# Transformer layer: low-rank feed-forward, causal attention, second feed-forward, with layer norms

A Trainium2 kernel in raw Bass for eight cores, and a series of changes to it. Each change is traced through the code, then its result is given.

Each of eight cores handles one batch entry, with `x` resident in SBUF as four chunks of 512 tokens by eight feature tiles. Python records one instruction list per engine: `Queue.do` adds an increment of that engine's semaphore and returns a token, `need` records a wait for tokens and skips `None`, and each `Landing` counts its own DMAs. `stream(F1, NCH)` runs the first feed-forward, then a loop over eight head pairs runs scores, exponentials and value products, while the generators `window` and `window7` fill spare PE time with projections, norms and output tiles. `stream(F2, NCH)` runs the second feed-forward and stores the result. The eight banks of `ps` are shared through `bank_free`, and reused SBUF regions through lists such as `st_free`, `qk_free` and `vslot_free`.

## The inputs

The reference program's inputs, by name, type and shape, before any split over the cores:

~~~text
L0_attn_x: float32 [8, 2048, 1024]
L0_attn_Q_w: float32 [16, 1024, 64]
L0_attn_Q_b: float32 [16, 64]
L0_attn_K_w: float32 [16, 1024, 64]
L0_attn_K_b: float32 [16, 64]
L0_attn_V_w: float32 [16, 1024, 64]
L0_attn_V_b: float32 [16, 64]
L0_attn_O_w: float32 [16, 64, 1024]
L0_attn_O_b: float32 [1024]
L0_ffn_U1: float32 [1024, 256]
L0_ffn_V1: float32 [256, 4096]
L0_ffn_b1: float32 [4096]
L0_ffn_U2: float32 [4096, 256]
L0_ffn_V2: float32 [256, 1024]
L0_ffn_b2: float32 [1024]
~~~

## The kernel

This version passes the check below. Parts that the changes do not touch are left out, as marked.

~~~python
import collections
import itertools
import numpy as np
import ml_dtypes
import concourse.bass as bass
import concourse.mybir as mybir
from concourse.bass_utils import run_bass_kernel_spmd
F32 = mybir.dt.float32
BF16 = mybir.dt.bfloat16
AF = mybir.ActivationFunctionType
OP = mybir.AluOpType
AX = mybir.AxisListType
S = 2048
D = 1024
NM = D // 128
NP = 8
RK = 256
DF = 4096
NF = DF // 128
TC = 512
NCH = S // TC
EPS = 1e-5
KB = 1024
C_B1, C_B2, C_QB, C_KB, C_OB, NCOL = 0, 32, 40, 48, 56, 64
class Queue:
    def __init__(self, nc, name):
        self.sem = nc.alloc_semaphore("q_" + name)
        self.name = name
        self.n = 0
        self.items = []
        self.passed = {}
    def need(self, *tokens):
        for t in tokens:
            if t is None:
                continue
            if isinstance(t, list):
                self.need(*t)
                continue
            sem, val = t
            if self.passed.get(id(sem), 0) >= val:
                continue
            self.passed[id(sem)] = val
            self.items.append(lambda e, sem=sem, val=val: e.wait_ge(sem, val))
    def do(self, fn):
        self.n += 1
        self.items.append(lambda e, fn=fn: fn(e).then_inc(self.sem, 1))
        return (self.sem, self.n)
    def run(self, fn):
        self.items.append(fn)
    def drained(self):
        return (self.sem, self.n)
    def play(self, e):
        for f in self.items:
            f(e)
class Landing:
    def __init__(self, nc, name):
        self.sem = nc.alloc_semaphore("d_" + name)
        self.n = 0
    def load(self, q, out, src):
        self.n += 16
        q.items.append(lambda e, out=out, src=src: e.dma_start(out, src).then_inc(self.sem, 16))
        return (self.sem, self.n)
def build_nc(debug=()):
    nc = bass.Bass("TRN2", target_bir_lowering=False, dynamic_dma_scratch_size=2048)
    def dram(name, shape, dt=F32, kind="ExternalInput"):
        return nc.dram_tensor(name, shape, dt, kind=kind).ap()
# ... lines 67 to 87 left out
    PE, ACT, DVE, POOL, SP = (Queue(nc, n) for n in ("pe", "act", "dve", "pool", "sp"))
    pos = [2176]
    def region(size):
        o = pos[0]
        pos[0] += size
        assert pos[0] <= 229344, pos[0]
        return o
    def at(name, shape, dt, off):
        return nc.alloc_sbuf_tensor_at(name, [128] + shape, dt, offset=off)
    R_X, R_YB, R_AT = region(64 * KB), region(32 * KB), region(32 * KB)
    R_V, R_QK, R_PT, R_W = region(24 * KB), region(24 * KB), region(8 * KB), region(16 * KB)
    R_SQ, R_RS, R_VAR = region(8 * KB), region(4 * KB), region(4 * KB)
    R_C = region(5 * KB)
# ... lines 101 to 127 left out
    ps = nc.alloc_psum_tensor("ps", [128, 8, 512], F32)
# ... lines 129 to 133 left out
    def load_x(c, i):
        t_x[c][i] = ld_x[c][i].load(SP, x[:, c, 2 * i:2 * i + 2, :], d_x[c, :, 2 * i:2 * i + 2, :])
    t_eps = POOL.do(lambda e: e.memset(epsc, EPS))
    def ln_cast(c, i, xb, x_ready, free=None, q=DVE):
        q.need(x_ready, free)
        return q.do(lambda e: e.tensor_copy(xb[:, 2 * i:2 * i + 2, :], x[:, c, 2 * i:2 * i + 2, :]))
# ... lines 140 to 145 left out
    def ln_sum(b, tiles, ready):
        PE.need(bank_free[b])
        t = None
        for m in range(NM):
            PE.need(ready[m // 2])
            f = lambda e, m=m: e.matmul(ps[:, b, :], ones, tiles[:, m, :], start=(m == 0), stop=(m == NM - 1))
            if m < NM - 1:
                PE.run(f)
            else:
                t = PE.do(f)
        return t
    def ln_var(slot, b1, t1, b2, t2, free):
        return ln_var2(slot, b2, t2, ln_var1(slot, b1, t1, free))
    def ln_var1(slot, b1, t1, free):
        ACT.need(t1, free)
        bank_free[b1] = ACT.do(lambda e: e.activation(rstd[:, slot, :], ps[:, b1, :], AF.Square))
        return bank_free[b1]
    def ln_var2(slot, b2, t2, t_sq):
        DVE.need(t_sq, t2)
        bank_free[b2] = DVE.do(lambda e: e.tensor_tensor(var[:, slot, :], ps[:, b2, :], rstd[:, slot, :], OP.subtract))
        return bank_free[b2]
    def ln_rstd(lo, hi, ready):
        ACT.need(ready, t_eps)
        t = ACT.do(lambda e: e.activation(var[:, lo:hi, :], var[:, lo:hi, :], AF.Ln, bias=epsc))
        ACT.need(t)
        return ACT.do(lambda e: e.activation(rstd[:, lo:hi, :], var[:, lo:hi, :], AF.Exp, scale=-0.5))
# ... lines 172 to 182 left out
    def u1_evict_half(F, c, m, b, tok, t_rstd):
        DVE.need(tok, t_rstd, F["pb_free"][c % 2])
        t = DVE.do(lambda e: e.tensor_tensor(F["pb"][:, c % 2, m, :], ps[:, b, :], rstd[:, 0, :], OP.mult))
        bank_free[b] = t
        F["t_pb"].setdefault(c, []).append(t)
        F["rstd0_free"] = t
    def u1_chunk(F, c, banks, xb, ready):
        return [u1_half(F, c, m, banks[m], xb, ready) for m in range(2)]
    def u1_evict(F, c, banks, toks, t_rstd):
        for m in range(2):
            u1_evict_half(F, c, m, banks[m], toks[m], t_rstd)
# ... lines 194 to 241 left out
    def new_ffn(**kw):
        F = dict(t_pb={}, t_gelu={}, t_u2={}, t_qm={}, pb_free=[None, None], qm_free=[None, None],
                 rstd0_free=None, t_xin={})
        F.update(kw)
        return F
# ... lines 247 to 250 left out
    NST = 6
# ... lines 252 to 262 left out
    st_n = [0]
    def stage(src):
        i = st_n[0] % NST
        st_n[0] += 1
        SP.need(st_free[i])
        return i, ld_st[i].load(SP, stg[:, i, :], src)
# ... lines 269 to 275 left out
    def load_v1u2(j):
        w_in["v1", j] = stage(d_v1[j].rearrange("p a f -> p (a f)"))
        w_in["u2", j] = stage(d_u2[j].rearrange("p c r -> p (c r)"))
# ... lines 279 to 287 left out
    def load_v2():
        for r in range(2):
            w_in["v2", r] = stage(d_v2[r])
# ... lines 291 to 368 left out
    def keep_mean(c, b, tok):
        DVE.need(tok, st_free[5] if c >= 2 else None)
        t_mu[c] = DVE.do(lambda e: e.tensor_copy(mu[c], ps[:, b, :]))
        bank_free[b] = [bank_free[b], t_mu[c]]
    L = {"sqf": sq_free, ("c", 0): cast0}
# ... lines 374 to 386 left out
    def ln1_prep(c, i):
        t = ln_cast(c, i, yb[:, c], t_x[c][i])
        L.setdefault(("c", c), []).append(t)
        L.setdefault(("s", c), []).append(ln_square(DVE, i, yb[:, c], t, L.get("sq1f"), sq1))
# ... lines 391 to 396 left out
    def x_center(c, m):
        DVE.need(t_mu[c], L["c", c][m // 2])
        F1["t_xin"][c, m] = DVE.do(lambda e: e.tensor_tensor(
            x[:, c, m, :], x[:, c, m, :], mu[c], OP.subtract))
# ... lines 401 to 414 left out
            def square():
                L.setdefault(("s2", c), []).append(ln_square(ACT, m // 2, x[:, c], t, L["sqf"], sq))
# ... lines 417 to 420 left out
    def ln2_stat(c, b):
        L["sqf"] = t = ln_sum(b, sq, L["s2", c])
        DVE.need(t, L.get("rstd1_free"))
        bank_free[b] = L["v2", c] = DVE.do(lambda e: e.tensor_copy(var[:, 1, :], ps[:, b, :]))
# ... lines 425 to 444 left out
    def put(c, s, fn, *args):
        extra.setdefault(NF * c + s, []).append(lambda: fn(*args))
# ... lines 447 to 496 left out
    def keep_weights():
        SP.need(F1["t_v1"], F1["t_u2w"], F1["t_u1"], F1["t_v2r"])
        t_sc.extend([ld_sc[0].load(SP, s_v1, v1b[:, :, :, :]), ld_sc[1].load(SP, s_u2, u2b[:, :, :]),
                     ld_sc[2].load(SP, s_u1, u1b[:, :, :]), ld_sc[3].load(SP, s_v2, v2r[:, :, :])])
    put(1, 9, keep_weights)
    V = [at(f"V{i}", [16, 2, 192], BF16, R_V + 12 * KB * i) for i in range(2)]
    QZ = [at(f"QZ{i}", [2, S], BF16, R_QK + 12 * KB * i) for i in range(2)]
    KM = [at(f"KM{i}", [S], BF16, R_QK + 12 * KB * i + 8 * KB) for i in range(2)]
# ... lines 505 to 510 left out
    LR = [at("LR0", [TC], F32, R_RS + 2 * KB), at("LR1", [TC], F32, R_VAR + 2 * KB)]
# ... lines 512 to 526 left out
    agenda = []
    def soon(ns, fn):
        agenda.append((now[0] + ns, fn))
    def run_due(upto=None):
        t = now[0] if upto is None else upto
        for a in [a for a in agenda if a[0] <= t]:
            agenda.remove(a)
            a[1]()
    def main_bank():
        ab_n[0] += 1
        return 6 + ab_n[0] % 2
    def side_bank():
        return 6 + (ab_n[0] + 1) % 2
    def w_load(i, src, free=None):
        SP.need(w_stage_free[i], free)
        return ld_w[i].load(SP, wst[:, i], src)
    def w_cast(i, t_ld, dst, free):
        POOL.need(t_ld, free)
        w_stage_free[i] = POOL.do(lambda e: e.tensor_copy(dst, wst[:, i]))
        return w_stage_free[i]
    def qk_proj(p, which, ch, q=DVE, b=None):
        s = (p + 1) % 2
        b = main_bank() if b is None else b
        PE.need(t_w["qk"[which], p], t_yb[ch], bank_free[b])
        t = None
        for k in range(NM):
            f = lambda e, k=k: e.matmul(ps[:, b, :], wqk[:, which, k, :], yb[:, ch, k, :],
                                        start=(k == 0), stop=(k == NM - 1))
            if k < NM - 1:
                PE.run(f)
                yield 1
            else:
                t = PE.do(f)
        if ch == NCH - 1:
            wq_free[which] = t
        if p == 0:
            n = nsqb_n[0] % 3
            nsqb_n[0] += 1
        else:
            n = 4 * which + ch
        nsq, nfree = (nsq_b, nsqb_free) if p == 0 else (nsq_a, nsq_free)
        csl = slice(TC * ch, TC * (ch + 1))
        q.need(t, qk_free[s], t_cols)
        if p == 0 and which == 1:
            q.need(L["mud", 0 if ch < 2 else 1])
        toks = []
        if which == 0:
            for h in range(2):
                r = slice(64 * h, 64 * h + 64)
                toks.append(DVE.do(lambda e, r=r, h=h: e.tensor_scalar(
                    QZ[s][r, h, csl], ps[r, b, :], cols[r, C_QB + p:C_QB + p + 1], None, OP.add)))
        elif q is ACT:
            toks.append(ACT.do(lambda e: e.activation(
                KM[s][:, csl], ps[:, b, :], AF.Identity, bias=cols[:, C_KB + p:C_KB + p + 1])))
        else:
            toks.append(DVE.do(lambda e: e.tensor_scalar(
                KM[s][:, csl], ps[:, b, :], cols[:, C_KB + p:C_KB + p + 1], None, OP.add)))
        bank_free[b] = toks[-1]
        t_QK.setdefault(p, []).extend(toks)
        t_QK[p, which, ch] = toks
        def squares():
            DVE.need(toks, nfree[n] if p or nfree[n] else st_free[3])
            if which == 0:
                for h in range(2):
                    r = slice(64 * h, 64 * h + 64)
                    tn = DVE.do(lambda e, r=r, h=h: e.tensor_tensor(
                        nsq[r, n, :], QZ[s][r, h, csl], QZ[s][r, h, csl], OP.mult))
            else:
                tn = DVE.do(lambda e: e.tensor_tensor(nsq[:, n, :], KM[s][:, csl], KM[s][:, csl], OP.mult))
            L["n", p, which, ch] = (n, tn)
        if p == 0:
            squares()
        else:
            soon(1300, squares)
        yield 1
    def norm(p, which, ch, b=None):
        n, tn = L["n", p, which, ch]
        nsq, nfree = (nsq_b, nsqb_free) if p == 0 else (nsq_a, nsq_free)
        b = side_bank() if b is None else b
        PE.need(tn, bank_free[b])
        t = PE.do(lambda e: e.matmul(ps[:, b, :], blk2, nsq[:, n, :], start=True, stop=True))
        nfree[n] = t
        DVE.need(t)
# ... lines 610 to 623 left out
    def bound_root(p):
        ACT.need(L["b", p])
        t = ACT.do(lambda e: e.activation(ucol[:, 3:4], ucol[:, 2:3], AF.Ln))
        ACT.need(t)
        L["u", p] = ACT.do(lambda e: e.activation(ucol[:, 3:4], ucol[:, 3:4], AF.Exp, scale=0.5))
    def bound_out(p):
        b = side_bank()
        PE.need(L["u", p], bank_free[b], t_cf)
        for h in range(2):
            f = lambda e, h=h: e.matmul(ps[:, b, h:h + 1], sel[:, h, :], ucol[:, 3:4], start=True, stop=True)
            if h == 0:
                PE.run(f)
# ... lines 636 to 656 left out
    def bound0_root(cs):
        v = uc0[:, cs[0]:cs[-1] + 1]
        ACT.need(L["b0", cs[0]])
        t = ACT.do(lambda e: e.activation(v, v, AF.Ln))
        ACT.need(t)
        L["u0", cs[0]] = ACT.do(lambda e: e.activation(v, v, AF.Exp, scale=0.5))
    def bound0_out(cs):
        b, n = side_bank(), len(cs)
        v = uc0[:, cs[0]:cs[-1] + 1]
        PE.need(L["u0", cs[0]], bank_free[b], t_cf)
        for h in range(2):
            f = lambda e, h=h: e.matmul(ps[:, b, n * h:n * h + n], sel[:, h, :], v, start=True, stop=True)
            if h == 0:
                PE.run(f)
# ... lines 671 to 681 left out
    def v_proj(gr, kt0, b=None):
        b = main_bank() if b is None else b
        PE.need(t_w["v", gr], t_yb[kt0 // 4], bank_free[b])
        for kt in (kt0, kt0 + 1):
            o = 256 * (kt - kt0)
            for k in range(NM):
                f = lambda e, k=k, kt=kt, o=o: e.matmul(
                    ps[:, b, o:o + 256], yb[:, kt // 4, k, 128 * (kt % 4):128 * (kt % 4 + 1)],
                    wvb[:, k, :], start=(k == 0), stop=(k == NM - 1))
                if k < NM - 1:
                    PE.run(f)
                    if k % 2:
                        yield 1
                else:
                    t = PE.do(f)
                    if kt == kt0:
                        yield 1
        DVE.need(t, vslot_free[gr % 2], t_vb[0])
        dst = V[gr % 2][:, kt0:kt0 + 2, :, :].rearrange("p t a (h d) -> p (t a) h d", h=3)[:, :, 0:3:2, :]
        td = DVE.do(lambda e: e.tensor_tensor(
            dst, ps[:, b, :].rearrange("p (a h d) -> p a h d", a=4, h=2),
            vbr[:, :].rearrange("p (a h d) -> p a h d", a=4, h=2), OP.add))
        t_V[gr, kt0] = t_V[gr, kt0 + 1] = td
        bank_free[b] = td
        if kt0 == 14:
            wv_free[0] = t
        yield 1
    def norm_mid(p, main, which):
        u = 0
        for _ in main:
            yield 1
            u += 1
            if u == 4:
                for w, ch in which:
                    yield from norm(p, w, ch)
    def go(gen):
        for _ in gen:
            pass
    def wqk_load(p, which):
        L["wl", p, which] = w_load(which, (d_wq if which == 0 else d_wk)[p])
    def wqk_cast(p, which):
        t_w["qk"[which], p] = w_cast(which, L["wl", p, which], wqk[:, which], wq_free[which])
    def wv_load(gr, j):
        L["vl", gr, j] = w_load(j, d_wv[2 * gr + j])
    def wv_cast(gr, j):
        t_w.setdefault(("v", gr), []).append(
            w_cast(j, L["vl", gr, j], wvb[:, :, 128 * j:128 * (j + 1)], wv_free[0]))
    t_vb = [None]
    def vb_load(gr):
        SP.need(L.get(("vbuse", gr - 1)))
        ld_vb.load(SP, vbr[:, 0:256], d_vb[0:1, 256 * gr:256 * (gr + 1)].partition_broadcast(128))
        t_vb[0] = ld_vb.load(SP, vbr[:, 256:512], d_vb[0:1, 256 * gr:256 * (gr + 1)].partition_broadcast(128))
    t_one, t_z = [], []
    def v_ones(i, k=None):
        POOL.need(st_free, L.get(("v1f", i)))
        v = V[i] if k is None else V[i][:, 4 * k:4 * k + 4]
        t_one.append(POOL.do(lambda e: e.memset(v[:, :, :, 64:128], 1.0)))
    def q_zeros(i):
        for h in range(2):
            r = slice(64 - 64 * h, 128 - 64 * h)
            POOL.need(POOL.drained())
            t_z.append(POOL.do(lambda e, h=h, r=r: e.memset(QZ[i][r, h, :], 0.0)))
        POOL.need(POOL.drained())
    first = [(d_wq, 0, wqk[:, 0]), (d_wk, 0, wqk[:, 1]), (d_wv, 0, wvb[:, :, 0:128]), (d_wv, 1, wvb[:, :, 128:256])]
    t_first = {}
    def first_load(n):
        i = n % 3
        SP.need(st_free[i])
        t_first[n] = ld_st[i].load(SP, stg[:, i, :], first[n][0][first[n][1]].rearrange("p a f -> p (a f)"))
    def first_cast(n):
        i = n % 3
        POOL.need(t_first[n], t_sc)
        dst = first[n][2]
        st_free[i] = POOL.do(lambda e: e.tensor_copy(dst, stg[:, i, :].rearrange("p (a f) -> p a f", a=NM)))
        if n < 2:
            t_w["qk"[n], 0] = st_free[i]
        else:
            t_w.setdefault(("v", 0), []).append(st_free[i])
    def first_stage():
        w_stage_free[0] = w_stage_free[1] = L["sq1f"]
        for w in range(2):
            wqk_load(1, w)
# ... lines 764 to 768 left out
    for n in range(4):
        put(2, n, first_cast, n)
        if n == 0:
            put(2, 0, first_load, 3)
    put(2, 4, v_ones, 0)
    put(2, 5, q_zeros, 1)
    put(2, 22, first_stage)
    put(2, 18, lambda: go(qk_proj(0, 0, 0, b=5)))
    put(2, 25, lambda: go(qk_proj(0, 1, 0, b=7)))
    put(2, 27, lambda: go(norm(0, 0, 0, 5)))
    put(2, 28, lambda: go(norm(0, 1, 0, 6)))
    put(2, 29, lambda: go(v_proj(0, 0, 7)))
    put(2, 31, lambda: go(v_proj(0, 2, 5)))
    put(3, 16, lambda: go(qk_proj(0, 0, 1, b=5)))
    put(3, 19, lambda: go(qk_proj(0, 1, 1, b=6)))
    put(3, 21, lambda: go(norm(0, 0, 1, 7)))
    put(3, 23, lambda: go(v_proj(0, 4, 5)))
    put(3, 24, lambda: go(norm(0, 1, 1, 6)))
    put(3, 27, bound0, (0, 1))
    put(3, 31, bound0_root, (0, 1))
    vslot_free = [t_one, t_one]
    stream(F1, NCH)
    POOL.need(F1["t_u2"][127], F1["t_gelu"][127])
    q_zeros(0)
    for b in range(3):
        bank_free[b] = [F1["t_gelu"][g] for g in range(125, 128) if g % 3 == b]
    def bridge():
        yield from v_proj(0, 6)
        for m in range(NM):
            if m == 1:
                yield from bound0_out((0, 1))
            ln2_tile(3, m, main_bank())
            yield 1
            yield 1
        mean_out(3, main_bank())
        L["v1f", 1] = [F1["qm_free"][1], L["mud", 2], L["mud", 3]]
        qk_free[0] = [t_z[2:], F1["qm_free"][1]]
        yield 1
        yield 1
        yield from qk_proj(0, 0, 2)
        if len(L["s2", 3]) < 4:
            run_due(1e12)
        b = main_bank()
        L["sqf"] = t = ln_sum(b, sq, L["s2", 3])
        def root():
# ... lines 814 to 817 left out
            for m in range(NM):
                soon(1500 + 700 * m, lambda m=m: ln2_scale(3, m, DVE, 0))
        for m in range(NM):
            yield 1
        soon(400, root)
        yield from qk_proj(0, 1, 2, ACT)
        yield from norm_mid(0, v_proj(0, 8), [(0, 2)])
        yield from norm_mid(0, v_proj(0, 10), [(1, 2)])
        bound0((2,))
        soon(1500, lambda: bound0_root((2,)))
        while t_yb[3] is None:
            run_due(agenda[0][0])
        yield from qk_proj(0, 0, 3)
        wqk_cast(1, 0)
        if ("u0", 2) not in L:
            run_due(1e12)
        yield from bound0_out((2,))
        yield from qk_proj(0, 1, 3, ACT)
        wqk_cast(1, 1)
        yield from norm_mid(0, v_proj(0, 12), [(0, 3)])
        yield from norm_mid(0, v_proj(0, 14), [(1, 3)])
        bound0((3,))
        soon(1500, lambda: bound0_root((3,)))
        L["vbuse", 0] = t_V[0, 15]
        L["v1f", 1].append(nsqb_free)
        for k in range(4):
            soon(2000 + 3000 * k, lambda k=k: v_ones(1, k))
    ORDER = [(0, 0), (1, 0), (0, 1), (1, 1), (2, 0), (2, 1), (3, 0), (3, 1)]
    ORDER7 = [(0, 0), (0, 1), (1, 0), (1, 1), (2, 0), (2, 1), (3, 0), (3, 1)]
    steps = []
    for p in range(NP):
        for it, (c, h) in enumerate(ORDER7 if p == NP - 1 else ORDER):
            n = 2 * c + 2
            for r in range(n):
                steps.append((p, c, h, r, n, 8 * p + it))
    t_s, t_e, t_av = {}, {}, {}
    LR_free = [L["rstd1_free"], L["rstd1_free"]]
    later = {}
    t_at = {}
    LAG = 3
    def tile_cols(c, kt):
        return max(0, 128 * (kt - 4 * c))
    def qk_step(i):
# ... lines 861 to 870 left out
        for j in range(2):
            kt = 2 * r + j
            f = lambda e, j=j, kt=kt: e.matmul(
                ps[:, 2 * sl + j, lo:TC], KM[s][:, 128 * kt:128 * (kt + 1)],
                QZ[s][:, h, TC * c + lo:TC * (c + 1)], start=True, stop=True)
            if j == 0:
                PE.run(f)
# ... lines 878 to 889 left out
        if r >= n - 2:
            f = 0 if r == n - 2 else 2
            v = pt[:, i % 4, :, :].rearrange("p a (b t) -> p (a b) t", t=128)[:, f:f + 6:5, :]
            POOL.need(t_e[i])
            L["pt", i] = POOL.do(lambda e, v=v: e.tensor_tensor(v, v, mask, OP.mult))
        if r == n - 1 and (i + 1 == len(steps) or steps[i + 1][0] != p):
            L["qkend", p] = t_e[i]
            qk_free[s] = t
    def av_step(i):
# ... lines 899 to 901 left out
        if r == 0:
            PE.need(bank_free[b])
        PE.need(L["pt", i], [t_V[gr, 2 * r + j] for j in range(2)], t_one)
        t = None
        for j in range(2):
            kt = 2 * r + j
            lo = tile_cols(c, kt)
            f = lambda e, kt=kt, lo=lo, j=j: e.matmul(
                ps[:, b, lo:TC], V[gr % 2][:, kt, pr, 64 * h:64 * h + 128], pt[:, i % 4, j, lo:TC],
                start=(kt == 0), stop=(kt == 4 * c + 3), skip_group_check=True)
            if j == 0:
                PE.run(f)
# ... lines 914 to 924 left out
        def invert():
            ACT.need(t_ln)
            tn.append(ACT.do(lambda e: e.activation(LR[q][vr, :], LR[q][vr, :], AF.Exp, scale=-1.0)))
        def multiply():
            DVE.need(tn, t_sc)
            td = DVE.do(lambda e: e.tensor_tensor(attn[vr, c, p, :], ps[vr, b, :], LR[q][vr, :], OP.mult))
            bank_free[b] = td
            LR_free[q] = td
            t_at[p, c, h] = td
        if i + 1 < len(steps) and steps[i + 1][4] == 2:
            invert()
            later.setdefault(i + LAG + 1, []).append(multiply)
        else:
            later.setdefault(i + LAG + 1, []).append(invert)
            later.setdefault(i + LAG + 2, []).append(multiply)
        if i + 1 == len(steps) or steps[i + 1][0] != p:
            if p % 2:
                vslot_free[gr % 2] = [t]
    def bound0_last():
        if ("u0", 3) not in L:
            run_due(1e12)
        yield from bound0_out((3,))
    def window(p):
        gr = p // 2 + 1
        new = p % 2 == 0 and gr < 4
        more = p + 2 < NP
        mains = [(lambda w=w, ch=ch: qk_proj(p + 1, w, ch)) for w in range(2) for ch in range(4)]
        if gr < 4:
            mains += [(lambda kt=kt: v_proj(gr, kt)) for kt in range(8 * (p % 2), 8 * (p % 2) + 8, 2)]
        if p == NP - 2:
            mains += [(lambda: o_tile(*o_most.popleft())) for _ in range(3)]
        after = {}
        if new:
            def new_v():
                vb_load(gr)
                for j in range(2):
                    wv_load(gr, j)
            after[-1] = new_v
            after[3] = lambda: [wv_cast(gr, j) for j in range(2)]
        if more:
            after[4] = lambda: wqk_load(p + 2, 0)
            after[6] = lambda: wqk_cast(p + 2, 0)
            after[8] = lambda: wqk_load(p + 2, 1)
            after[10] = lambda: wqk_cast(p + 2, 1)
        if p == 0:
            yield from bridge()
        if -1 in after:
            after[-1]()
        pend, square_at, bank_at, root_at = list(range(8)), {}, 0.0, None
        def one_norm(n):
            nonlocal root_at, bank_at
            if ("n", p + 1, n // 4, n % 4) not in L:
                run_due(1e12)
            yield from norm(p + 1, n // 4, n % 4)
            bank_at = now[0] + 1300
            if n == 7:
                bound(p + 1)
                root_at = now[0] + 2700
        def small(n, u):
            nonlocal root_at
            if pend and now[0] >= max(bank_at, square_at.get(pend[0], 1e12)) and (u <= 5 or n >= 9):
                yield from one_norm(pend.pop(0))
            elif root_at is not None and ("u", p + 1) not in L and now[0] >= root_at:
                bound_root(p + 1)
                root_at += 1700
            elif root_at is not None and ("u", p + 1) in L and now[0] >= max(root_at, bank_at) and u <= 5:
                root_at = None
                yield from bound_out(p + 1)
        for n, mk in enumerate(mains):
            u = 0
            for _ in mk():
                yield 1
                u += 1
                if p == 0 and n == 0 and u == 7:
                    yield from bound0_last()
                elif u < 8:
                    yield from small(n, u)
            bank_at = now[0] + (2300 if n < 4 else 1500)
            if n < 8:
                square_at[n] = now[0] + (3800 if n < 4 else 2900)
            if n in after:
                after[n]()
        while pend:
            yield from one_norm(pend.pop(0))
        if ("b", p + 1) in L and ("u", p + 1) not in L:
            bound_root(p + 1)
        if p + 1 not in t_nb:
            yield from bound_out(p + 1)
        if gr < 4 and p % 2:
            L["vbuse", gr] = t_V[gr, 15]
    wo = at("wo", [NM, NP, 128], BF16, R_W)
    wos = at("wos", [3, NP, 128], F32, R_V)
    xb3 = [at("xb3a", [NM, TC], BF16, R_QK + 12 * KB), at("xb3b", [NM, TC], BF16, R_V)]
    u1c = at("u1c", [NM, RK], BF16, R_QK + 20 * KB)
# ... lines 1019 to 1023 left out
    hb2 = at("hb2", [4, TC], BF16, R_PT)
    ld_wo = [Landing(nc, f"wo{i}") for i in range(3)]
    F2 = new_ffn(b2=b2h, t_b2=t_b2h, u1=u1c, v1=v1c, u2=u2c, v2=v2c, hb=hb2, pb=pb2, qm=qm2)
    t_wo = [None] * NM
    t_x2 = [[None] * NM for _ in range(NCH)]
    wos_free = [None] * 3
    WO = (2, 3, 4, 5, 6, 7, 0, 1)
    def wo_load(n):
        SP.need(wos_free[n % 3], vslot_free[0])
        L["wo", n] = ld_wo[n % 3].load(SP, wos[:, n % 3], d_wo[WO[n]])
    def wo_cast(n):
        m = WO[n]
        DVE.need(L["wo", n], wv_free[0], w_stage_free, wq_free[m] if m < 2 else None)
        wos_free[n % 3] = t_wo[m] = DVE.do(lambda e: e.tensor_copy(wo[:, m], wos[:, n % 3]))
        if n + 3 < NM:
            wo_load(n + 3)
    def o_tile(c, m, np=NP - 1):
        b = main_bank()
        PE.need(t_wo[m], bank_free[b])
        t = None
        for k in range(np):
            PE.need([t_at[k, c, h] for h in range(2)])
            f = lambda e, k=k: e.matmul(ps[:, b, :], wo[:, m, k, :], attn[:, c, k, :], start=(k == 0), stop=(k == np - 1))
            if k < np - 1:
                PE.run(f)
                yield 1
            else:
                t = PE.do(f)
        DVE.need(t, t_cols)
        t = DVE.do(lambda e: e.scalar_tensor_tensor(
            x[:, c, m, :], ps[:, b, :], cols[:, C_OB + m:C_OB + m + 1], x[:, c, m, :], OP.add, OP.add))
        bank_free[b] = t
        if np == NP:
            t_x2[c][m] = t
        yield 1
    def o_last(c, m, b=None):
        b = side_bank() if b is None else b
        PE.need(t_wo[m], bank_free[b], [t_at[NP - 1, c, h] for h in range(2)])
        t = PE.do(lambda e: e.matmul(ps[:, b, :], wo[:, m, NP - 1, :], attn[:, c, NP - 1, :], start=True, stop=True))
        DVE.need(t)
        t = DVE.do(lambda e: e.tensor_tensor(x[:, c, m, :], ps[:, b, :], x[:, c, m, :], OP.add))
        bank_free[b] = t
        t_x2[c][m] = t
        yield 1
    def ln3_cast(c, i):
        if ("c3", c) not in L:
            L["c3", c], L["s3", c] = [None] * 4, [None] * 4
        t = ln_cast(c, i, xb3[c % 2], t_x2[c][2 * i:2 * i + 2], L.get(("xb3f", c % 2)))
        L["c3", c][i] = t
        L["s3", c][i] = ln_square(POOL, i, xb3[c % 2], t, [nsq_free, L.get("sq3f")], sq)
    ln3_prep = ln3_cast
    def ffn2_weights():
        SP.need(L["ybend"], t_sc)
        F2["t_v1"] = [ld_sc[0].load(SP, v1c[:, :, :, :], s_v1)] * 8
        F2["t_u2w"] = [ld_sc[1].load(SP, u2c[:, :, :], s_u2)] * 8
        SP.need(L["qk6"])
        F2["t_u1"] = ld_sc[2].load(SP, u1c[:, :, :], s_u1)
    o_most = collections.deque((c, m) for c in (0, NCH - 1) for m in WO)
    O_GATE = (9, 17, 29)
    O_END = 2
    def window7():
        full = collections.deque((c, m) for c in range(1, NCH - 1) for m in WO)
        last = collections.deque(WO)
        stage, since, k1, held = 0, 0, {}, collections.deque()
        def last_one():
            nonlocal stage, since
            m = last.popleft()
            assert (0, m) not in o_most
            yield from o_last(0, m)
            if m % 2:
                ln3_cast(0, m // 2)
            if not last:
                stage, since = 1, 0
        while o_most or full or last or held or stage < 6:
            moved = False
            if stage == 1 and since >= 2:
                b1 = main_bank()
                k1["t1"] = ln_sum(b1, xb3[0], L["c3", 0])
                for m in range(NM):
                    yield 1
                k1["t1"] = ln_var1(0, b1, k1["t1"], None)
                stage, since, moved = 2, 0, True
            elif stage == 2 and since >= 2:
                b2 = main_bank()
                t2 = ln_sum(b2, sq, L["s3", 0])
                L["sq3f"] = t2
                for m in range(NM):
                    yield 1
                k1["v"] = ln_var2(0, b2, t2, k1["t1"])
                stage, since, moved = 3, 0, True
            elif stage == 3 and since >= 1:
                L["r3", 0] = ln_rstd(0, 1, k1["v"])
                F2["pb_free"][0] = wos_free
                L["xb3f", 0] = []
                stage, since = 4, 0
            elif stage in (4, 5) and since >= 2:
                b, m = main_bank(), stage - 4
                t = u1_half(F2, 0, m, b, xb3[0], None)
                for _ in range(NM):
                    yield 1
                u1_evict_half(F2, 0, m, b, t, L["r3", 0])
                L["xb3f", 0].append(t)
                stage, since, moved = stage + 1, 1, True
            while held and stage >= 3:
                ln3_cast(1, held.popleft())
            tile = None
            if full and rounds[0] >= O_GATE[full[0][0]]:
                c, m = full.popleft()
                tile = o_tile(c, m, NP)
            elif o_most and (len(o_most) > O_END or rounds[0] >= 40):
                c, m = o_most.popleft()
                tile = o_tile(c, m)
            if tile is not None:
                for u, _ in enumerate(tile):
                    yield 1
                    if u in (2, 5) and last and rounds[0] >= O_GATE[0] and (0, last[0]) not in o_most:
                        yield from last_one()
                if c == 1 and m % 2:
                    held.append(m // 2)
                since += 1
                moved = True
            elif last and rounds[0] >= O_GATE[0] and (0, last[0]) not in o_most:
                main_bank()
                yield from last_one()
                moved = True
            if not moved:
                if rounds[0] >= 40:
                    since += 1
                else:
                    yield 0
    hooks = {(6, 4): lambda: [wo_load(n) for n in range(3)]}
    for n, k in enumerate(((6, 11), (6, 14), (6, 18), (6, 22), (6, 26), (6, 30), (7, 0), (7, 2))):
        hooks[k] = lambda n=n: wo_cast(n)
    hooks[7, 14] = ffn2_weights
    rounds = [0]
    win, acc, want, share = None, 0, 0, {}
    def spread(p, first, last, units):
        spare = []
        for k in range(first, last):
            i = 40 * p + k
            r, n = steps[i][3:5]
            act = 580 if r == n - 1 else 1020
            pe = 218 if r == n - 1 else 431
            for d, t in ((0, 600), (1, 620)):
                j = i - LAG - d
                if j >= 0 and steps[j][3] == steps[j][4] - 1:
                    act += t
            if i >= LAG:
                r, n = steps[i - LAG][3:5]
                pe += 218 if r == n - 1 else 380 if r == n - 2 else 431
            spare.append(act - pe)
        lo, hi = -2000.0, 8000.0
        for _ in range(60):
            mid = (lo + hi) / 2
            lo, hi = (mid, hi) if sum(max(0.0, mid + v) for v in spare) < 216.0 * units else (lo, mid)
        f = [max(0.0, hi + v) / 216.0 for v in spare]
        f = [0.5 * f[j] + 0.25 * (f[max(j - 1, 0)] + f[min(j + 1, len(f) - 1)]) for j in range(len(f))]
        return dict(zip(range(first, last), itertools.accumulate(f)))
    def pull(upto):
        nonlocal acc
        while acc < upto:
            got = next(win, None)
            if not got:
                return
            acc += got
            now[0] += 216 * got
            run_due()
    for i in range(len(steps) + LAG + 3):
        if i < len(steps):
            p, c, h, r, n, it = steps[i]
            k = i - 40 * p
            if k == 0:
                if win is not None:
                    pull(10 ** 6)
                if p == NP - 1:
                    L["ybend"] = wq_free
                    L["qk6"] = qk_free[1]
                    L["xb3f", 0] = qk_free[1]
                    L["xb3f", 1] = wos_free
                win = window(p) if p < NP - 1 else window7()
                acc = 0
                if p == 0:
                    share = {k: 13 + 4 * k if k < 4 else 25 + 6.5 * (k - 3) for k in range(12)}
                    share.update({k: 77 + v for k, v in spread(p, 12, 38, 19 + 96 + 9).items()})
                elif p < NP - 2:
                    share = spread(p, 0, 38, 96 + 9)
                elif p == NP - 2:
                    share = spread(p, 0, 40, 64 + 9 + 21)
                else:
                    share = spread(p, 0, 40, 7 * (len(o_most) - O_END) + 8 * 16 + 8 + 32)
            rounds[0] = k if p == NP - 1 else 0
            if (p, k) in hooks:
                hooks[p, k]()
            while p == 0 and c not in t_nb0:
                pull(acc + 1)
            qk_step(i)
            want = share.get(k, 0)
        elif i == len(steps):
            rounds[0] = 40
            for b in range(4):
                bank_free[b] = t_e[len(steps) - 1 - (1 if (len(steps) - 1) % 2 != b // 2 else 0)]
        for fn in later.pop(i, []):
            fn()
        tight = False
        if LAG <= i < len(steps) + LAG:
            j = i - LAG
            tight = steps[j][3] == 0 and j > 0 and steps[j - 1][4] == 2 and i < len(steps)
        if tight:
            pull(want)
        if LAG <= i < len(steps) + LAG:
            av_step(i - LAG)
        if i < len(steps) and not tight:
            pull(want)
        elif len(steps) <= i < len(steps) + LAG:
            pull(acc + 2)
    ACT.do(lambda e: e.activation(small[:, 25:26], epsc, AF.Gelu_apprx_tanh))
    go(win)
    F2["t_v2"] = None
    SP.need(t_av[len(steps) - 1], t_at[7, 3, 1])
    F2["t_v2"] = ld_sc[3].load(SP, v2c[:, :, :], s_v2)
    F2["qm_free"] = [[t_av[len(steps) - 1]], [t_av[len(steps) - 1]]]
    for g in range(-4, 0):
        F2["t_u2"][g] = t_av[len(steps) - 1]
    F2["pb_free"][1] = wos_free
    ld_out = Landing(nc, "out")
    mu2 = at("mu2", [2, TC], F32, R_V + 20 * KB)
    ld_mu2 = [Landing(nc, f"mu2{i}") for i in range(2)]
    t_mu2 = {}
    def mean_load(c):
        SP.need(L["mud", c], t_av[len(steps) - 1], [F2["t_xin"][c - 2, m] for m in range(NM)] if c >= 2 else None)
        t_mu2[c] = ld_mu2[c % 2].load(SP, mu2[:, c % 2, :], s_mu[c:c + 1, :].partition_broadcast(128))
    def mean_in(c, m):
        DVE.need(t_mu2[c], L["c3", c][m // 2], t_x2[c][m])
        F2["t_xin"][c, m] = DVE.do(lambda e: e.tensor_tensor(
            x[:, c, m, :], x[:, c, m, :], mu2[:, c % 2, :], OP.add))
    def out_tile(c, m, b):
        t = ffn_v2(F2, c, m, b)
        SP.need(t)
        ld_out.load(SP, d_out[c, :, m, :], x[:, c, m, :])
    def f2_stat(c, b1, b2):
        a = ln_sum(b1, xb3[c % 2], L["c3", c])
        b = ln_sum(b2, sq, L["s3", c])
        L["sq3f"] = b
        L["v3", c] = ln_var(0, b1, a, b2, b, F2["rstd0_free"])
    def f2_break(c):
        t = ln_rstd(0, 1, L["v3", c + 1])
        tk = u1_chunk(F2, c + 1, (6, 7), xb3[(c + 1) % 2], None)
        L["xb3f", (c + 1) % 2] = tk
        u1_evict(F2, c + 1, (6, 7), tk, t)
    extra = {}
    for n, (g, b) in enumerate(((3, 5), (4, 6), (5, 7), (6, 5), (22, 5), (22, 6), (23, 7), (23, 5))):
        put(0, g, lambda n=n, b=b: go(o_last(3, WO[n], b)))
    for c in range(NCH):
        if c >= 1:
            for m in range(8):
                put(c, 4 + m if m < 6 else 16 + m if c + 1 < NCH else 4 + m, out_tile, c - 1, m,
                    (7, 5, 6)[m % 3] if m < 6 or c + 1 == NCH else 5)
        if c + 1 < NCH:
            if c >= 1:
                for i in range(4):
                    put(c, 8 + 2 * i, ln3_prep, c + 1, i)
            put(c, 18, f2_stat, c + 1, 5, 6)
            put(c, 21, f2_break, c)
        put(c, 0, mean_load, c)
        for m in range(8):
            put(c, 22 + m, mean_in, c, m)
    stream(F2, NCH)
    for m in range(NM):
        out_tile(3, m, (5, 6, 7)[m % 3])
    SP.need((ld_out.sem, ld_out.n))
    with nc.Block() as blk:
        blk.sync(SP.play)
        blk.tensor(PE.play)
        blk.scalar(ACT.play)
        blk.vector(DVE.play)
        blk.gpsimd(POOL.play)
    return nc
def host_inputs(inputs):
    f = lambda n: np.asarray(inputs["L0_" + n])
    x = f("attn_x")
    def proj(w):
        w = w.transpose(1, 0, 2).reshape(NM, 128, NP, 128)
        return np.ascontiguousarray(w.transpose(2, 1, 0, 3))
    cols = np.zeros((128, NCOL), np.float32)
    for off, v in ((C_B1, f("ffn_b1")), (C_B2, f("ffn_b2")), (C_QB, f("attn_Q_b")), (C_KB, f("attn_K_b")),
                   (C_OB, f("attn_O_b"))):
        v = v.reshape(-1, 128).T
        cols[:, off:off + v.shape[1]] = v
    cbf = np.zeros((128, 4, 128), np.float32)
    cbf[:, 0] = 1.0 / D
    cbf[0:64, 1, 0:64] = 1.0
    cbf[64:128, 1, 64:128] = 1.0
    cbf[:, 2] = cbf[:, 3] = np.triu(np.ones((128, 128), np.float32))
    cf = np.zeros((128, 2, 128), np.float32)
    cf[0, 0, :] = -0.125
    cf[64, 1, :] = -0.125
    c = np.ascontiguousarray
    common = dict(
        u1=c(f("ffn_U1").reshape(2, 4, 128, RK).transpose(0, 2, 1, 3)),
# ... lines 1323 to 1325 left out
        wq=proj(f("attn_Q_w")), wk=proj(f("attn_K_w")), wv=proj(f("attn_V_w")),
        wo=c(f("attn_O_w").reshape(NP, 128, NM, 128).transpose(2, 1, 0, 3)),
        cols=cols, vb=c(f("attn_V_b").reshape(1, D)),
        cbf=cbf.astype(ml_dtypes.bfloat16), cf=cf, of=np.full((128, 128), 1.0 / D, np.float32))
    return [dict(common, x=c(x[b].reshape(NCH, TC, NM, 128).transpose(0, 3, 2, 1))) for b in range(8)]
def kernel(**inputs):
    in_maps = host_inputs(inputs)
    nc = build_nc()
    res = run_bass_kernel_spmd(nc, in_maps, core_ids=list(range(8)))
    out = np.empty((8, S, D), np.float32)
    for b in range(8):
        out[b] = res.results[b]["out"].transpose(0, 3, 2, 1).reshape(S, D)
    return out
~~~

## The check

Each version is built for the chip and then run in the instruction-level simulator with its race detector on. The run must end, and the outputs must be finite and agree with the reference within bounds. A version can fail by a data race (a PSUM bank conflict among them), a semaphore race, a deadlock, NaN or inf, wrong values, a read of memory that it has not written, or a refusal by the build. The simulator fills memory that was never written with NaN and refuses most reads of bytes that still belong to an earlier tile.

## Change 1, to the kernel above

~~~diff
--- before.py
+++ after.py
@@ -840,8 +840,7 @@
         soon(1500, lambda: bound0_root((3,)))
         L["vbuse", 0] = t_V[0, 15]
         L["v1f", 1].append(nsqb_free)
-        for k in range(4):
-            soon(2000 + 3000 * k, lambda k=k: v_ones(1, k))
+        v_ones(1)
     ORDER = [(0, 0), (1, 0), (0, 1), (1, 1), (2, 0), (2, 1), (3, 0), (3, 1)]
     ORDER7 = [(0, 0), (0, 1), (1, 0), (1, 1), (2, 0), (2, 1), (3, 0), (3, 1)]
     steps = []
@@ -951,8 +950,6 @@
         mains = [(lambda w=w, ch=ch: qk_proj(p + 1, w, ch)) for w in range(2) for ch in range(4)]
         if gr < 4:
             mains += [(lambda kt=kt: v_proj(gr, kt)) for kt in range(8 * (p % 2), 8 * (p % 2) + 8, 2)]
-        if p == NP - 2:
-            mains += [(lambda: o_tile(*o_most.popleft())) for _ in range(3)]
         after = {}
         if new:
             def new_v():
~~~

The four deferred `v_ones(1, k)` calls become one `v_ones(1)` at the end of `bridge`, and `window(6)` no longer runs three `o_tile` calls. Two things are to be checked: whether `L["v1f", 1]` and `st_free` cover every earlier user of the bytes of `V[1]` at that call, and whether `window(6)` still issues every `norm`, `bound_root` and `bound_out` for pair 7.

`v_ones(1)` waits on POOL for `st_free` and `L["v1f", 1]`. `bridge` builds that list after the `ln2_tile(3, ...)` calls and `mean_out(3, ...)`, from `F1["qm_free"][1]`, `L["mud", 2]` and `L["mud", 3]`, and appends `nsqb_free` one line before the call. By then all eight `norm` calls of pair 0 are queued: four from the first stream, four from `norm_mid`. Later pairs use `nsq_free`, so the four deferred calls waited for these same tokens. Without `k` the memset covers all 16 tiles, and its token is in `t_one` before `v_proj(1, ...)` waits for `vslot_free[1]`. The bytes are covered.

In `window(6)` `gr` is 4, so `mains` holds the eight `qk_proj` calls. Whatever `small` leaves is taken by `while pend:`; `one_norm` first runs the deferred squares if its own is still missing, and entry 7 calls `bound(p + 1)`. The two closing tests then call `bound_root` and `bound_out` where still owed, and `pull(10 ** 6)` drains the window before pair 7. `o_most` simply enters `window7` with 16 tiles, and both calls of `last_one` first test that `(0, last[0])` has left it.

Verdict: it passes the check.

Result: the version passed the check.

## Change 2, to the kernel above

~~~diff
--- before.py
+++ after.py
@@ -1084,7 +1084,7 @@
     def window7():
         full = collections.deque((c, m) for c in range(1, NCH - 1) for m in WO)
         last = collections.deque(WO)
-        stage, since, k1, held = 0, 0, {}, collections.deque()
+        stage, since, k1 = 0, 0, {}
         def last_one():
             nonlocal stage, since
             m = last.popleft()
@@ -1094,7 +1094,7 @@
                 ln3_cast(0, m // 2)
             if not last:
                 stage, since = 1, 0
-        while o_most or full or last or held or stage < 6:
+        while o_most or full or last or stage < 6:
             moved = False
             if stage == 1 and since >= 2:
                 b1 = main_bank()
@@ -1124,8 +1124,6 @@
                 u1_evict_half(F2, 0, m, b, t, L["r3", 0])
                 L["xb3f", 0].append(t)
                 stage, since, moved = stage + 1, 1, True
-            while held and stage >= 3:
-                ln3_cast(1, held.popleft())
             tile = None
             if full and rounds[0] >= O_GATE[full[0][0]]:
                 c, m = full.popleft()
@@ -1139,7 +1137,7 @@
                     if u in (2, 5) and last and rounds[0] >= O_GATE[0] and (0, last[0]) not in o_most:
                         yield from last_one()
                 if c == 1 and m % 2:
-                    held.append(m // 2)
+                    ln3_cast(1, m // 2)
                 since += 1
                 moved = True
             elif last and rounds[0] >= O_GATE[0] and (0, last[0]) not in o_most:
~~~

The `held` queue is removed, so `window7` calls `ln3_cast(1, m // 2)` directly after each odd tile of chunk 1. Two things are to be checked: whether the squares of chunk 1 enter `sq` only after `ln_sum(b2, sq, L["s3", 0])` has read those of chunk 0, and whether `xb3[1]` is free and both `t_x2[1]` tokens are set at each call.

One buffer `sq` serves both chunks. `ln3_cast` squares on POOL behind `[nsq_free, L.get("sq3f")]`, and `L["sq3f"]` is first set in stage 2, after `ln_sum(b2, sq, L["s3", 0])`. PE there waits for its bank and the squares of chunk 0, not for any square of chunk 1.

`o_most` enters with 13 tiles and stops at 2, so 11 run, seven yields each. `share` gives about 62 units through round 8, nearly nine tiles. From round 9 the two tiles left take about four `last_one` calls; the `elif` branch takes the rest and leaves stage 1 with `since` at 0. It stays 0 until gate 17 opens chunk 1. Tiles `(1, 2)` and `(1, 3)` raise it to 2, and `ln3_cast(1, 1)` has been queued before stage 1 runs. `(1, 4)` and `(1, 5)` come before stage 2. At `m = 2` PE reads `sq[:, 2, :]`, which POOL overwrites with chunk 1 under no wait in either direction.

`xb3[1]` waits for `wos_free`, and `o_tile` with `np == NP` has set both `t_x2[1]` tokens, so the second place holds.

Verdict: it fails with a data race.

Result: the version failed with a data race.

~~~text
RaceCondition: Single-core race (core 0)
READ(sq_46) without proper synchronization with prior op WRITE(sq_46) which is Pool instruction #175, but this READ is only synchronized with Pool instructions through #173.
Prior Instruction I-8912 :  PL TensorTensor out=[dt.bfloat16@sq_46_set+1024:[[4096, 128], [1, 1024]]] in=[dt.bfloat16@xb3b_86_set+1024:[[4096, 128], [1, 1024]], dt.bfloat16@xb3b_86_set+1024:[[4096, 128], [1, 1024]]] op=AluOpType.mult  update:S[q_pool]++1
Current Instruction I-4396 :  PE Matmult out=[dt.float32@ps_set+3584:[[4096, 128], [1, 512]]] in=[dt.bfloat16@sq_46_set+1024:[[4096, 128], [1, 512]], dt.bfloat16@cb_49_set:[[512, 128], [1, 128]]] start_tensor_calc=False stop_tensor_calc=False tile_size=(128, 128) tile_position=(0, 0) 
~~~

## Change 3, to the kernel above

~~~diff
--- before.py
+++ after.py
@@ -1271,13 +1271,10 @@
         L["xb3f", (c + 1) % 2] = tk
         u1_evict(F2, c + 1, (6, 7), tk, t)
     extra = {}
-    for n, (g, b) in enumerate(((3, 5), (4, 6), (5, 7), (6, 5), (22, 5), (22, 6), (23, 7), (23, 5))):
-        put(0, g, lambda n=n, b=b: go(o_last(3, WO[n], b)))
     for c in range(NCH):
         if c >= 1:
             for m in range(8):
-                put(c, 4 + m if m < 6 else 16 + m if c + 1 < NCH else 4 + m, out_tile, c - 1, m,
-                    (7, 5, 6)[m % 3] if m < 6 or c + 1 == NCH else 5)
+                put(c, 4 + m, out_tile, c - 1, m, (7, 5, 6)[m % 3])
         if c + 1 < NCH:
             if c >= 1:
                 for i in range(4):
~~~

The eight `o_last(3, WO[n], b)` calls are removed from the second feed-forward stream, and `out_tile` returns to uniform slots and rotating banks. Two things are to be checked: whether `x[:, 3, m, :]` receives the head-pair-7 product and `t_x2[3][m]` is set before `ln3_cast` and `mean_in` use them, and whether `out_tile` finds its inputs and `ps` banks 5 to 7 ready in the new slots.

`o_most` holds the tiles of chunks 0 and 3, and `o_tile` runs them with `np=NP - 1`, so its loop ends at `k = 6` and leaves `t_x2[c][m]` unset. The product with `attn[:, c, NP - 1, :]` is added in `o_last`. `last_one` calls it as `o_last(0, m)`; for chunk 3 the calls stood in the loop that the diff deletes. `x[:, 3, m, :]` therefore carries seven of eight head pairs for all eight `m`. `t_x2[3]` keeps its initial `None` entries, which `need` passes over with `continue`, so `ln3_cast(3, i)` and `mean_in(3, m)` proceed silently on finite but incomplete data.

`out_tile` for chunk `c - 1` now fills slots 4 to 11 of chunk `c`. `mean_in` for that chunk sits at slots 22 to 29 of the chunk before, and `f2_stat` and `f2_break`, which share banks 5 to 7, come later at 18 and 21. The slots are in order.

Tokens 1536 to 2047 lose 128 of the 1024 rows of the output projection, in the residual and in the third norm's statistics.

Verdict: it gives wrong values.

Result: the version gave wrong values.

~~~text
output 0 (8, 2048, 1024): relative error 4.125e-02 (under 2e-2 is asked for); farthest at (4, 1733, 797): -0.1229856088757515 for -1.3105162382125854
~~~
